# A change to a kernel

A Trainium2 kernel in raw Bass. Each change is traced through the code before it is run; then its result is given, and at the end why.

## The kernel

This version passes the check below. Parts that the changes do not touch are left out, as marked.

~~~python
from contextlib import ExitStack
import numpy as np
import concourse.bass as bass
from concourse import mybir
ALU = mybir.AluOpType
ACT = mybir.ActivationFunctionType
AX = mybir.AxisListType
F32 = mybir.dt.float32
BF16 = mybir.dt.bfloat16
I32 = mybir.dt.int32
F16 = mybir.dt.float16
U8 = mybir.dt.uint8
F8 = mybir.dt.float8e4
P = 128
D = 128
BANK = 512
# ... lines 17 to 22 left out
class Shapes:
    def __init__(self, n_nodes, n_edges):
        self.N, self.E = n_nodes, n_edges
        self.NP = 125
        self.NB = n_nodes // self.NP
        self.EP = 125
        self.TG = 5
        self.NG = n_edges // (self.EP * self.TG)
        self.NT = self.NG * self.TG
        assert self.NP * self.NB == n_nodes and self.NT * self.EP == n_edges and self.NG % 2 == 1
        self.CH = -(-n_nodes // BANK)
        self.NBC = 4
        self.NC = -(-self.NB // self.NBC)
        self.MARGIN = 30
        self.node_end = [min(n_nodes, (c + 1) * self.NBC * self.NP) for c in range(self.NC)]
        def last(per):
            groups = -(-n_edges // per)
            return [groups - 1 if e == n_nodes else
# ... lines 41 to 50 stand in the diff
        self.DT = 2
        self.build_group = last(self.EP * self.DT)
        self.DG = self.NT // self.DT
        self.GB = self.DG + 1
        self.DW = 20
        self.NX = 27
        self.A_COLS = 12 * self.NB
        self.B_FROM = 5 * self.NB
# ... lines 59 to 68 stand in the diff
                if max(lo, self.cols(c)[0]) < min(hi, self.node_end[c])]
    def blocks(self, c):
        return range(c * self.NBC, min(self.NB, (c + 1) * self.NBC))
class Plan:
    LEAD = 5
    PARTS = 3
    RATE = 2.3
    AFTER = 9
    def __init__(self, s):
        self.GB = s.GB
# ... lines 79 to 93 left out
        for n, e in enumerate(ends):
# ... lines 95 to 118 left out
    def put(self, name, slot, i):
        self.at.setdefault((name, slot), []).append(i)
# ... lines 121 to 128 left out
    def dense(self, s):
        ends, slot, budget = [], 0, 0.0
        for n in range(LAYERS * s.NC):
            lo, hi = s.cols(n % s.NC)
            cost = (hi - lo) / (s.NBC * s.NP)
            if n < s.NC:
                slot, budget = (slot, budget) if slot > s.build_group[n] + 1 else (s.build_group[n] + 2, 0.0)
            for b in range(s.NB):
                for i in range(self.PARTS):
# ... lines 138 to 141 left out
                    self.units.setdefault(slot, []).append((n, b, i))
            ends.append(slot)
        return ends
RING = 10
SB_RING = 5
PS_RING = 2
def carve(base, offset, dims, dt):
    size = {F32: 4, I32: 4, F16: 2, BF16: 2, U8: 1}[dt]
    n = size
    for d in dims:
        n *= d
    v = base[:, offset:offset + n]
    if dt != U8:
        v = v.bitcast(dt)
    if len(dims) == 2:
        v = v.rearrange("p (a b) -> p a b", b=dims[1])
    if len(dims) == 3:
        v = v.rearrange("p (a b c) -> p a b c", b=dims[1], c=dims[2])
    return v, offset + -(-n // 32) * 32
def fast_path(nc, s, t, table, counts, inv, outT, spill):
    plan = Plan(s)
    NC, NB, NP, EP, GB, NT, N = s.NC, s.NB, s.NP, s.EP, s.GB, s.NT, s.N
    T, G, W, FT = s.FTG, s.FG, s.W, s.FT
    U, KEPT = 5, 3
    EVEN = NP + NP % 2
    KEYS = s.A_COLS + s.DW * NB - s.B_FROM
    CHUNK = s.NBC * NP
# ... lines 169 to 177 stand in the diff
        def sb(name, shape, dt=F32):
            k[name] = ctx.enter_context(nc.sbuf_tensor("f_" + name, shape, dt))
            return k[name]
        ps = ctx.enter_context(nc.psum_tensor("f_ps", [P, 8 * BANK], F32))
        ident, mean, cent = sb("ident", [P, P]), sb("mean", [P, P]), sb("cent", [P, P])
        weights = {n: sb(n, [P, D]) for n in SAGE + GINE}
        col = {n: sb(n, [P, 1]) for n in ("b1", "b2", "b3", "bu1", "bu2", "eps1", "epsln")}
        be1, unit = sb("be1", [P, D]), sb("unit", [P, 1])
        be2, be2rest, be2parts = sb("be2", [P, D]), sb("be2rest", [P, D]), sb("be2parts", [P, 3, D], BF16)
        ones = sb("ones", [P, P], BF16)
        src_idx = sb("src_idx", [P, NT], I32)
        table_idx = sb("table_idx", [P, FT], I32)
        group_ends = sb("group_ends", [1, 2, G], I32)
        first, last = sb("first", [1, NT], I32), sb("last", [1, NT], I32)
        key, low = sb("key", [P, NT]), sb("low", [P, NT])
        dst_abs = sb("dst_abs", [P, FT])
        next_key = sb("next_key", [P, NT], F16)
        iota = sb("iota", [P, CHUNK], F16)
# ... lines 196 to 199 left out
        c25 = sb("c25", [P, N], U8)
        flag = sb("flag", [P, 4])
        adj = sb("adj", [P, NB, -(-(N + s.DW) // 4) * 4], U8)
        flat = adj[:, :, :].rearrange("p b n -> p (b n)")
        region = sb("region", [P, 19968], U8)[:, :]
        keys, o = carve(region, 0, (U, KEYS), F16)
        lows, o = carve(region, o, (U, s.DT, P), F16)
        nexts, o = carve(region, o, (s.DG, NB), F16)
        iota_i, _ = carve(region, 0, (CHUNK,), I32)
# ... lines 209 to 214 stand in the diff
        quot, o = carve(early, o, (NT,), F32)
        tmp, o = carve(early, o, (3, NT), F32)
# ... lines 217 to 223 stand in the diff
        viol, o = carve(flat, o, (4 * NT + 2 * G,), F32)
        bound, o = carve(flat, o, (2, G), F32)
        rstdT, o = carve(flat, o, (N,), F32)
        dst_tile, o = carve(flat, o, (FT,), I32)
        uT = rcntT
        x_rows = parts[:, 3:6, :, :].rearrange("p a b d -> p (a b d)")[:, 0:2 * NB * D].bitcast(F32).rearrange(
            "p (b d) -> p b d", d=D)
        stats = sb("stats", [P, NB, 6])
        moments = sb("moments", [P, NB, 2])
        std0, shift0 = sb("std0", [P, NB]), sb("shift0", [P, NB])
        cinv, rstd = sb("cinv", [P, NB]), sb("rstd", [P, NB])
        sem = semaphores(nc, ctx, "f_")
# ... lines 236 to 248 left out
        dense_done, agg_kept, mixed, active, x2_ready = (sem("dense_done"), sem("agg_kept"), sem("mixed"),
                                                         sem("active"), sem("x2_ready"))
        count_out = sem("count_out")
        count_in = [sem(f"count_in{i}") for i in range(2)]
        counted, clipped, rcnt_ready, inv_out = sem("counted"), sem("clipped"), sem("rcnt_ready"), sem("inv_out")
        rcnt_in = [sem(f"rcnt_in{i}") for i in range(2)]
        rstd_out, rstd_in, h_scaled = sem("rstd_out"), sem("rstd_in"), sem("h_scaled")
        rows_mixed, rows_kept = sem("rows_mixed"), sem("rows_kept")
        rows_out = [sem(f"rows_out{i}") for i in range(2)]
# ... lines 258 to 263 stand in the diff
            sem("node_added"), sem("stored"))
        tile_in, dst_tile_in, abs_ready = sem("tile_in"), sem("dst_tile_in"), sem("abs_ready")
        order_in, checked, flagged, be2_ready = sem("order_in"), sem("checked"), sem("flagged"), sem("be2_ready")
        def build_ps(g):
            return (g % KEPT) * BANK
        def dense_ps(n):
            return (3 + n % 2) * BANK
        O_PS, T_PS, COUNT_PS = 5 * BANK, 6 * BANK, 7 * BANK
        CENT_PS, VAR_PS = 7 * BANK, 6 * BANK
        def rows_ps(q):
            return (q % 2) * BANK
        def width(c):
            lo, hi = s.cols(c)
            return hi - lo
        def at(a, c):
            lo, hi = s.cols(c)
            return a[:, lo:hi]
# ... lines 281 to 286 left out
        def in_nodes(a, c):
            lo, hi = s.cols(c)
            return a[lo:hi]
        def part(l, i, c):
            b = s.blocks(c)
            return parts[0:NP, (l % 2) * 3 + i, b[0]:b[-1] + 1, :].rearrange("p b d -> p (b d)")
        def rest_rows(j):
            return rest[0:NP, j % 2, 0:len(s.blocks(j % NC)) * D]
        def t_rows(c):
            return ps[0:NP, T_PS:T_PS + len(s.blocks(c)) * D]
        def z_ps(g, j):
            o = (g % ZS) * BANK + j * D
            return ps[:, o:o + D]
        def z_group(g):
# ... lines 301 to 307 stand in the diff
        def node_ps(c, i):
            o = i * BANK if c == NC - 1 else (ZS + AG + i) * BANK
            return ps[:, o:o + width(c)]
        def node_due(g, offset):
            return [c for c in range(NC) if s.node_group[c] + offset == g]
        block = ctx.enter_context(nc.Block())
        @block.sync
        def _(sp):
            sp.dma_start(src_idx[0:EP, :], t["src_pt"]).then_inc(idx_in, 16)
# ... lines 317 to 331 left out
            for n in SAGE:
                sp.dma_start(weights[n][:, :], t["L0_gnn_" + n + "T"]).then_inc(sage_in, 16)
            sp.dma_start(xT[:, :], t["xT"]).then_inc(xT_in, 16)
            sp.wait_ge(eye, 5)
            for q in range(NC):
                lo, hi = s.cols(q)
                sp.wait_ge(kept, s.build_group[q] + 1)
                sp.dma_start(counts[:, lo:hi].rearrange("(a b) n -> a b n", a=1),
                             adj[P - 1:P, :, lo:hi]).then_inc(count_out, 16)
                sp.wait_ge(count_out, 16 * (q + 1))
                sp.dma_start(c25[0:NB, lo:hi], counts[:, lo:hi]).then_inc(count_in[q % 2], 16)
# ... lines 343 to 349 left out
            sp.dma_start(table_idx[:, :], t["src_tiles"]).then_inc(tile_in, 16)
            sp.dma_start(group_ends[:, :, :].rearrange("a b g -> a (b g)"), t["group_ends"]).then_inc(tile_in, 16)
            sp.wait_ge(summed, GB)
            for g in range(EA):
                sp.dma_start(ea[:, g, 0:s.tiles(g) * P], edge_columns(g)).then_inc(ea_in[g], 16)
            for c in range(NC):
                b = s.blocks(c)
                sp.wait_ge(rows_kept, c + 1)
                sp.dma_start(table[b[0] * NP:(b[-1] + 1) * NP, :].rearrange("(b p) d -> p b d", p=NP),
                             grows[0:NP, c % 2, 0:len(b) * D].rearrange("p (b d) -> p b d", d=D)
# ... lines 360 to 367 left out
            for g in range(END):
                if EA <= g < G:
                    sp.wait_ge(z_ready, g - EA + 1)
                    sp.dma_start(ea[:, g % EA, 0:s.tiles(g) * P], edge_columns(g)).then_inc(ea_in[g % EA], 16)
                for c in node_due(g, STORE):
# ... lines 373 to 376 left out
        def _(pool):
            pool.iota(iota_i[:, :], pattern=[[1, CHUNK]], base=0, channel_multiplier=0).then_inc(chain, 1)
# ... lines 379 to 381 left out
            pool.tensor_copy(iota[:, :], iota_i[:, :]).then_inc(made, 1)
# ... lines 383 to 390 left out
            pool.tensor_tensor(cent[:, :], ident[:, :], mean[:, :], ALU.subtract).then_inc(eye, 1)
            pool.memset(ones[:, :], 1.0).then_inc(eye, 1)
            pool.memset(c25[:, :], 0).then_inc(eye, 1)
            for j in range(LAYERS * NC):
                l, c = j // NC, j % NC
                if l == 0:
                    pool.wait_ge(high, j + 1)
                    pool.tensor_tensor(rest_rows(j), h_rows(c), part(0, 0, c), ALU.subtract).then_inc(rest0, 1)
# ... lines 399 to 401 left out
                pool.tensor_copy(part(l, 1, c), rest_rows(j)).then_inc(mid, 1)
                pool.wait_ge(mid, j + 1)
                pool.tensor_tensor(part(l, 2, c), rest_rows(j), part(l, 1, c), ALU.subtract).then_inc(lowest, 1)
            pool.wait_ge(rows_out[0], 16 * ((NC + 1) // 2))
            pool.wait_ge(rows_out[1], 16 * (NC // 2))
            pool.wait_ge(tile_in, 32)
            for g in range(G):
                for j in range(s.tiles(g)):
                    if j == 0 and g >= RW:
# ... lines 411 to 417 stand in the diff
            n = [0]
            def step(ins):
                n[0] += 1
                ins.then_inc(keyed, 1)
                dve.wait_ge(keyed, n[0])
            def edge_keys(a, b):
                src, dst = src_idx[0:EP, a:b], dst_idx[0:EP, a:b]
                t0, t1, t2, q = tmp[0:EP, 0, a:b], tmp[0:EP, 1, a:b], tmp[0:EP, 2, a:b], quot[0:EP, a:b]
                step(dve.tensor_scalar(t0, src, -float(NP // 2), 1.0 / NP, ALU.add, ALU.mult))
                step(dve.tensor_scalar(t1, t0, ROUND, None, ALU.add))
                step(dve.tensor_scalar(q, t1, ROUND, None, ALU.subtract))
                step(dve.scalar_tensor_tensor(out=low[0:EP, a:b], in0=q, scalar=-float(NP), in1=src, op0=ALU.mult,
                                              op1=ALU.add))
                dve.wait_ge(dst_in, 32)
                step(dve.tensor_tensor(t0, dst, firsts[0:EP, 0, a:b], ALU.subtract))
                step(dve.scalar_tensor_tensor(out=key[0:EP, a:b], in0=t0, scalar=float(NB), in1=q, op0=ALU.mult,
                                              op1=ALU.add))
                step(dve.tensor_tensor(t1, dst, firsts[0:EP, 1, a:b], ALU.subtract))
                step(dve.scalar_tensor_tensor(out=t2, in0=t1, scalar=float(NB), in1=q, op0=ALU.mult, op1=ALU.add))
# ... lines 437 to 443 left out
            def invert0():
# ... lines 445 to 447 left out
                dve.scalar_tensor_tensor(out=shift0[0:NP, :], in0=moments[0:NP, :, 0], scalar=-1.0, in1=std0[0:NP, :],
                                         op0=ALU.mult, op1=ALU.mult).then_inc(scaled0, 1)
            def key_onehots(g):
# ... lines 451 to 453 left out
                if g == s.DG:
                    dve.tensor_scalar(keys[0:EP, slot, 0:s.DW * NB], iota[0:EP, 0:s.DW * NB], key[0:EP, tt:tt + 1],
                                      None, ALU.is_equal)
                else:
                    dve.tensor_scalar(keys[0:EP, slot, 0:s.A_COLS], iota[0:EP, 0:s.A_COLS], key[0:EP, tt:tt + 1],
                                      None, ALU.is_equal)
                    dve.tensor_scalar(keys[0:EP, slot, s.A_COLS:KEYS], iota[0:EP, s.B_FROM:s.DW * NB],
                                      key[0:EP, tt + 1:tt + 2], None, ALU.is_equal)
                    dve.tensor_scalar(lows[0:EP, slot, 1, 0:EVEN], iota[0:EP, 0:EVEN], low[0:EP, tt + 1:tt + 2],
                                      None, ALU.is_equal)
                dve.tensor_scalar(lows[0:EP, slot, 0, 0:EVEN], iota[0:EP, 0:EVEN], low[0:EP, tt:tt + 1],
                                  None, ALU.is_equal).then_inc(onehots, 1)
            def next_onehots(i):
                a, b = i * s.NX, min(s.DG, (i + 1) * s.NX)
                wide = [EP, b - a, NB]
                dve.tensor_tensor(
                    nexts[0:EP, a:b, :],
                    iota[0:EP, 0:NB].rearrange("p (a b) -> p a b", a=1).to_broadcast(wide),
                    next_key[0:EP, 2 * a + 1:2 * b:2].rearrange("p (g a) -> p g a", a=1).to_broadcast(wide),
                    ALU.is_equal).then_inc(nexts_in, 1)
# ... lines 474 to 476 left out
            def split_rest(j):
# ... lines 478 to 480 left out
                dve.tensor_tensor(rest_rows(j), t_rows(c), part(l, 0, c), ALU.subtract).then_inc(rest_ready, 1)
# ... lines 482 to 490 left out
            def mean_rows(i):
# ... lines 492 to 500 left out
                dve.tensor_tensor(work[:, i % 2, 0:width(c)], ps[:, dense_ps(i):dense_ps(i) + width(c)], at(rcntT, c),
                                  ALU.mult).then_inc(agg_kept, 1)
            def add_residual(c):
# ... lines 504 to 507 left out
                dve.scalar_tensor_tensor(out=at(xT, c), in0=ps[:, O_PS:O_PS + width(c)], scalar=col["b3"][:, 0:1],
                                         in1=at(xT, c), op0=ALU.add, op1=ALU.add).then_inc(x2_ready, 1)
            def keep_rows(c):
# ... lines 511 to 514 left out
                for i, b in enumerate(s.blocks(c)):
                    ins = dve.scalar_tensor_tensor(
                        out=grows[0:NP, c % 2, i * D:(i + 1) * D],
                        in0=ps[0:NP, rows_ps(c) + i * D:rows_ps(c) + (i + 1) * D], scalar=rstd[0:NP, b:b + 1],
                        in1=be1[0:NP, :], op0=ALU.mult, op1=ALU.add)
# ... lines 520 to 546 left out
            dve.tensor_scalar(col["eps1"][:, :], col["eps1"][:, :], 1.0, None, ALU.add).then_inc(be2_ready, 1)
            dve.tensor_scalar(be2[:, :], be2[:, :], 1.0 / UNIT, None, ALU.mult).then_inc(be2_ready, 1)
            dve.wait_ge(be2_ready, 2)
            dve.tensor_copy(be2parts[:, 0, :], be2[:, :]).then_inc(be2_ready, 1)
            dve.wait_ge(be2_ready, 3)
            dve.tensor_tensor(be2rest[:, :], be2[:, :], be2parts[:, 0, :], ALU.subtract).then_inc(be2_ready, 1)
            dve.wait_ge(be2_ready, 4)
            dve.tensor_copy(be2parts[:, 1, :], be2rest[:, :]).then_inc(be2_ready, 1)
            dve.wait_ge(be2_ready, 5)
            dve.tensor_tensor(be2parts[:, 2, :], be2rest[:, :], be2parts[:, 1, :], ALU.subtract).then_inc(be2_ready, 1)
            def window_onehots(g):
                lo, hi = s.window[g]
# ... lines 559 to 567 stand in the diff
                dve.scalar_tensor_tensor(out=at(uT, c), in0=at(hT, c), scalar=col["eps1"][:, 0:1], in1=at(rstdT, c),
                                         op0=ALU.mult, op1=ALU.mult).then_inc(h_scaled, 1)
            def node_sum(c):
                dve.wait_ge(node_mixed, c + 1)
                dve.wait_ge(h_scaled, c + 1)
                dve.tensor_tensor(at(uT, c), at(uT, c), node_ps(c, 0), ALU.add).then_inc(node_summed, 1)
            def node_add(c):
                dve.wait_ge(down_mixed, c + 1)
                dve.scalar_tensor_tensor(out=at(xT, c), in0=node_ps(c, 0), scalar=col["bu2"][:, 0:1], in1=at(xT, c),
                                         op0=ALU.add, op1=ALU.add).then_inc(node_added, 1)
            def check_input():
# ... lines 579 to 581 left out
                n_at = [0]
                def more(count):
                    n_at[0] += count
                    return viol[0:1, n_at[0] - count:n_at[0]]
                def over(a, gap, b):
                    dve.scalar_tensor_tensor(out=more(a.shape[-1]), in0=a, scalar=float(gap), in1=b, op0=ALU.subtract,
                                             op1=ALU.is_gt).then_inc(checked, 1)
                over(L2, s.A_COLS // NB - 1, F2)
                over(F2[:, 0:DG], -float(s.B_FROM // NB), FB)
                over(LB, s.DW - 1, F2[:, 0:DG])
# ... lines 592 to 604 stand in the diff
                for i, limit, op in small:
                    dve.tensor_scalar(more(1), F[:, i:i + 1], limit, None, op).then_inc(checked, 1)
                dve.wait_ge(checked, 8 + len(small))
                dve.memset(flag[:, :], 0.0).then_inc(flagged, 1)
                dve.wait_ge(flagged, 3)
                dve.tensor_reduce(flag[0:1, 0:1], viol[0:1, 0:n_at[0]], AX.X, ALU.max).then_inc(flagged, 1)
                dve.wait_ge(order_in, 32)
                dve.tensor_tensor(order_gt[0:EP, :], order[0:EP, 0, :], order[0:EP, 1, :], ALU.is_gt
                                  ).then_inc(flagged, 1)
                dve.wait_ge(flagged, 5)
                dve.tensor_reduce(flag[0:EP, 1:2], order_gt[0:EP, :], AX.X, ALU.max).then_inc(flagged, 1)
                dve.tensor_reduce(flag[0:NB, 2:3], c25[0:NB, :], AX.X, ALU.max).then_inc(flagged, 1)
                dve.wait_ge(flagged, 7)
                dve.tensor_scalar(flag[0:NB, 2:3], flag[0:NB, 2:3], 15.5, None, ALU.is_gt).then_inc(flagged, 1)
                dve.wait_ge(flagged, 8)
                dve.tensor_reduce(flag[:, 3:4], flag[:, 0:3], AX.X, ALU.max).then_inc(flagged, 1)
            def keep_flag():
                dve.wait_ge(flagged, 10)
                dve.tensor_scalar(spill[0:1, 0:1], ps[0:1, 7 * BANK:7 * BANK + 1], 0.5, None,
                                  ALU.is_gt).then_inc(flagged, 1)
# ... lines 625 to 627 left out
            dve.tensor_copy(dst_abs[:, :], dst_tile[:, :]).then_inc(abs_ready, 1)
            dve.wait_ge(abs_ready, 1)
            for g in range(OH_AHEAD):
                window_onehots(g)
            check_input()
            for g in range(END):
                if g == 2:
                    keep_flag()
                if 3 <= g < 3 + NC:
                    node_scale(g - 3)
                for c in node_due(g, SUM):
# ... lines 639 to 649 stand in the diff
                    dve.tensor_tensor(pre[:, g % PR, 0:w], z_group(g), rows[:, g % RW, 0:w],
                                      ALU.add).then_inc(pre_ready, 1)
            dve.wait_ge(flagged, 11)
        @block.scalar
        def _(act):
            act.wait_ge(idx_in, 16)
            act.wait_ge(dst_in, 32)
            act.dma_start(x_rows[0:NP, 0:HALF, :], t["x"][0:HALF * NP, :].rearrange("(b p) d -> p b d", p=NP)
                          ).then_inc(x_in[0], 16)
# ... lines 659 to 662 left out
            def keep_block(g):
# ... lines 664 to 668 left out
                act.copy(adj[:, :, bass.ds(base, s.DW)],
# ... lines 670 to 690 left out
            def split_high(j):
# ... lines 692 to 700 left out
                act.copy(part(l, 0, c), t_rows(c) if l else h_rows(c)).then_inc(high, 1)
            def keep_turned(c):
                nb = len(s.blocks(c))
                act.wait_ge(turned, c + 1)
                act.copy(at(hT, c).rearrange("f (b p) -> f b p", p=NP),
# ... lines 706 to 713 left out
            for slot in range(plan.slots):
# ... lines 715 to 719 left out
                    normalise0(b)
                for c in plan.due("square", slot):
                    square(c)
                for c in plan.due("std", slot):
                    root(c)
                for i in plan.due("relu", slot):
                    activate(i)
                for j in plan.due("high", slot):
                    split_high(j)
# ... lines 729 to 734 stand in the diff
                        act.wait_ge(node_mixed, c - 1)
                    act.copy(aT[:, c % 2, 0:width(c)], agg_ps(c, *s.cols(c))).then_inc(taken, 1)
# ... lines 737 to 748 stand in the diff
            pe.wait_ge(made, 3)
            def sum_group(g):
                o, slot = build_ps(g), g % U
                if g >= KEPT:
                    pe.wait_ge(kept, g - KEPT + 1)
                pe.wait_ge(onehots, g + 1)
                wide = s.DW * NB if g == s.DG else s.A_COLS
                pe.matmul(ps[:, o:o + wide], lows[0:EP, slot, 0, :], keys[0:EP, slot, 0:wide], start=True,
                          stop=g == 0, skip_group_check=True)
                if g:
                    pe.wait_ge(nexts_in, (g - 1) // s.NX + 1)
                    ins = pe.matmul(ps[:, o:o + NB], lows[0:EP, (g - 1) % U, 1, :], nexts[0:EP, g - 1, :], start=False,
                                    stop=False, skip_group_check=True)
                if g < s.DG:
                    ins = pe.matmul(ps[:, o + s.B_FROM:o + s.DW * NB], lows[0:EP, slot, 1, :],
                                    keys[0:EP, slot, s.A_COLS:KEYS], start=False, stop=True, skip_group_check=True)
# ... lines 765 to 771 left out
            def variance(c):
                lo, hi = s.cols(c)
                pe.wait_ge(squared, c + 1)
                for b in s.blocks(c):
                    ins = pe.matmul(ps[0:NP, VAR_PS + b:VAR_PS + b + 1], late[:, c % 2, b * NP - lo:(b + 1) * NP - lo],
                                    mean[:, 0:1], start=True, stop=True)
                ins.then_inc(var_ready, 1)
            def turn(j):
# ... lines 780 to 788 left out
                for i, b in enumerate(s.blocks(c)):
# ... lines 790 to 796 left out
            def count(q):
                lo, hi = s.cols(q)
                pe.wait_ge(count_in[q % 2], 16 * (q // 2 + 1))
                if q >= DIRECT:
                    pe.wait_ge(clipped, q)
                    pe.matmul(ps[:, COUNT_PS:COUNT_PS + width(q)], ones[:, :], c25[:, lo:hi].bitcast(F8), start=True,
# ... lines 803 to 808 left out
            def mix_layer(i):
# ... lines 810 to 820 left out
                pe.matmul(o, weights[f"W{l + 1}l"][:, :], work[:, i % 2, 0:width(c)], start=True, stop=False)
                pe.matmul(o, weights[f"W{l + 1}r"][:, :], at(hT, c), start=False, stop=True).then_inc(mixed, 1)
            def mix_rows(c):
# ... lines 824 to 829 left out
                for i, b in enumerate(s.blocks(c)):
# ... lines 831 to 834 left out
            def dense_unit(i, b, p):
                l, c = i // NC, i % NC
                lo, hi = s.cols(c)
# ... lines 838 to 844 left out
                ins = pe.matmul(ps[:, dense_ps(i):dense_ps(i) + width(c)], parts[0:NP, (l % 2) * 3 + p, b, :],
                                adj[0:NP, b, lo:hi].bitcast(F8), start=b == 0 and p == 0,
# ... lines 847 to 866 left out
            def mix(g):
                pe.wait_ge(ea_in[g % EA], 16 * (g // EA + 1))
                if g >= ZS:
                    pe.wait_ge(pre_ready, g - ZS + 1)
                else:
                    pe.wait_ge(rows_kept, NC)
                for j in range(s.tiles(g)):
                    ins = pe.matmul(z_ps(g, j), ea[:, g % EA, j * P:(j + 1) * P], weights["We1"][:, :], start=True,
                                    stop=True)
                ins.then_inc(z_ready, 1)
            def node_mix(c):
                lo, hi = s.cols(c)
                pe.wait_ge(taken, c + 1)
                if c == NC - 1:
                    pe.wait_ge(pre_ready, G)
                elif c:
                    pe.wait_ge(node_added, c)
                else:
                    pe.wait_ge(flagged, 11)
                pe.matmul(node_ps(c, 0), weights["We2"][:, :], aT[:, c % 2, 0:hi - lo], start=True, stop=False)
                for i in range(3):
                    ins = pe.matmul(node_ps(c, 0), be2parts[:, i, :], c25[:, lo:hi].bitcast(F8), start=False,
# ... lines 889 to 898 left out
            for g in range(END):
                if g + AHEAD < G:
                    mix(g + AHEAD)
                if g == 0:
                    pe.wait_ge(flagged, 9)
                    pe.matmul(ps[0:1, 7 * BANK:7 * BANK + 1], flag[:, 3:4], unit[:, 0:1],
                              start=True, stop=True).then_inc(flagged, 1)
                for c in node_due(g, MIX):
                    node_mix(c)
                for c in node_due(g, UP):
                    node_up(c)
                for c in node_due(g, DOWN):
# ... lines 911 to 926 stand in the diff
    def sem(name):
        taken.append(nc.alloc_semaphore(prefix + name))
        return taken[-1]
    def clear():
        nc.clear_and_free_semaphores(taken)
        nc.all_engine_barrier()
    ctx.callback(clear)
    return sem
def chunk(s, c):
    return min(BANK, s.N - c * BANK)
def layer_norm(nc, s, k, name):
    with ExitStack() as ctx:
        st = ctx.enter_context(nc.sbuf_tensor(name + "_st", [P, 4, s.NB], F32))
        sq = ctx.enter_context(nc.sbuf_tensor(name + "_sq", [P, s.NB, D], F32))
        sem = semaphores(nc, ctx, name)
# ... lines 942 to 949 left out
        def _(dve):
# ... lines 951 to 955 left out
            step(dve.tensor_reduce(st[0:s.NP, 0, :], x, AX.X, ALU.add))
            step(dve.tensor_scalar(st[0:s.NP, 1, :], st[0:s.NP, 0, :], 1.0 / D, None, ALU.mult))
            step(dve.tensor_tensor(h, x, bc(1), ALU.subtract))
            step(dve.tensor_tensor(q, h, h, ALU.mult))
            step(dve.tensor_reduce(st[0:s.NP, 2, :], q, AX.X, ALU.add))
            step(dve.tensor_scalar(st[0:s.NP, 3, :], st[0:s.NP, 2, :], 1.0 / D, EPS_LN, ALU.mult, ALU.add))
            dve.wait_ge(rt, 1)
            step(dve.reciprocal(st[0:s.NP, 1, :], st[0:s.NP, 0, :]))
            step(dve.tensor_tensor(q, h, bc(1), ALU.mult))
# ... lines 965 to 969 left out
def turn_rows(nc, s, k, table, weight, name):
    with ExitStack() as ctx:
        sem = semaphores(nc, ctx, name)
# ... lines 973 to 1011 left out
        def _(sp):
            src = k["hn"][0:s.NP, :].rearrange("p (b d) -> p b d", d=D)
            if weight:
                src = g[0:s.NP, :, :]
                sp.wait_ge(out_ready, nch)
            sp.dma_start(table.rearrange("(b p) d -> p b d", p=s.NP), src).then_inc(stored, 16)
            sp.wait_ge(stored, 16)
def zero_sums(nc, s, k, n):
    with ExitStack() as ctx:
        block = ctx.enter_context(nc.Block())
        @block.tensor
        def _(pe):
            for c in range(n):
                pe.matmul(k["ps"][:, c * BANK:(c + 1) * BANK], k["zeros"][:, 0:P], k["zeros"][:, :],
                          start=True, stop=False, skip_group_check=True)
# ... lines 1027 to 1045 left out
def edge_pass(nc, s, t, k, table, kind, chunks, name):
    first, n_ch = chunks
    W = sum(chunk(s, first + c) for c in range(n_ch))
    gine, sage = kind == "gine", kind == "sage"
    R, Z = SB_RING, PS_RING
    LEAD = RING - 1
    TC = s.TG + 1
    dst = k["dst_abs"]
    with ExitStack() as ctx:
        def sb(n, shape, dt=F32):
            return ctx.enter_context(nc.sbuf_tensor(name + n, shape, dt))
        sem = semaphores(nc, ctx, name)
        onehot = sb("_oh", [P, W])
        oh_ready, agg_done = sem("_oh_ready"), sem("_agg_done")
        if kind != "count":
# ... lines 1061 to 1063 left out
            gathered = [sem(f"_gathered{j}") for j in range(RING)]
        if gine:
            ea = sb("_ea", [P, 2, s.TG * s.EP])
            pre = sb("_pre", [P, R, D])
            msg = sb("_msg", [P, R, D])
            ea_in = [sem(f"_ea_in{h}") for h in range(2)]
            z_ready, pre_ready, msg_ready = sem("_z_ready"), sem("_pre_ready"), sem("_msg_ready")
# ... lines 1071 to 1073 left out
        if kind != "count":
            @block.gpsimd
            def _(pool):
                def step(i, j):
                    pool.wait_ge(slot_ready, i * RING + j + 1)
                    pool.sem_inc(started, 1)
                    pool.indirect_dma_start(
                        out=rows[0:s.EP, j, :], out_offset=None, in_=table,
                        in_offset=bass.IndirectOffsetOnAxis(ap=slot_idx[0:s.EP, j:j + 1], axis=0),
                    ).then_inc(gathered[j], 16)
                tile_loop(pool, s, step)
        if gine:
            @block.sync
            def _(sp):
                def load(i, h):
                    g = i * 2 + h
                    sp.wait_ge(z_ready, g * s.TG + 1)
                    sp.dma_start(ea[:, h, :], t["edge_attr_T"][:, bass.ds(g * s.TG * s.EP, s.TG * s.EP)]).then_inc(ea_in[h], 16)
# ... lines 1092 to 1096 left out
        def _(dve):
            dve.sem_inc(oh_ready, 1)
            if gine:
                dve.sem_inc(pre_ready, R)
            if kind != "count":
                dve.tensor_copy(slot_idx[0:s.EP, 0:LEAD], k["src_idx"][0:s.EP, 0:LEAD]).then_inc(slot_ready, LEAD)
            def step(i, j):
                tt = i * RING + j
                dve.wait_ge(agg_done, tt + 1)
                for c in range(n_ch):
                    w = chunk(s, first + c)
                    ins = dve.tensor_scalar(onehot[0:s.EP, c * BANK:c * BANK + w], k["iota"][0:s.EP, 0:w],
                                            float((first + c) * BANK), dst[0:s.EP, bass.ds(tt, 1)],
                                            ALU.add, ALU.is_equal)
                ins.then_inc(oh_ready, 1)
                if kind != "count":
                    q = (j + LEAD) % RING
                    dve.tensor_copy(slot_idx[0:s.EP, q:q + 1],
                                    k["src_idx"][0:s.EP, bass.ds(tt + LEAD, 1)]).then_inc(slot_ready, 1)
                if gine:
                    dve.wait_ge(z_ready, tt + 1 + TC)
                    dve.wait_ge(gathered[j], (i + 1) * 16)
                    dve.wait_ge(msg_ready, tt + 1)
                    dve.tensor_tensor(pre[0:s.EP, j % R, :], z_ps(j), rows[0:s.EP, j, :],
                                      ALU.add).then_inc(pre_ready, 1)
            tile_loop(dve, s, step)
        if gine:
            @block.scalar
            def _(act):
                act.sem_inc(msg_ready, R)
                def step(i, j):
                    tt = i * RING + j
                    act.wait_ge(pre_ready, tt + 1 + R)
                    act.wait_ge(agg_done, tt + 1)
                    act.activation(msg[0:s.EP, j % R, :], pre[0:s.EP, j % R, :], ACT.Gelu).then_inc(msg_ready, 1)
                tile_loop(act, s, step)
        @block.tensor
        def _(pe):
            pe.sem_inc(agg_done, 1)
            if gine:
                pe.sem_inc(z_ready, TC)
            def mix(i, j):
# ... lines 1139 to 1141 left out
                pe.wait_ge(pre_ready, tt + 1 + R - Z)
                pe.matmul(z_ps(j), ea[:, j // s.TG, (j % s.TG) * s.EP:(j % s.TG + 1) * s.EP], k["We1"][:, :],
                          start=True, stop=True).then_inc(z_ready, 1)
            def step(i, j):
# ... lines 1146 to 1151 left out
                if gine:
                    pe.wait_ge(msg_ready, tt + 1 + R)
                    message = msg[0:s.EP, j % R, :]
                elif sage:
                    pe.wait_ge(gathered[j], (i + 1) * 16)
# ... lines 1157 to 1159 left out
                for c in range(n_ch):
                    w = chunk(s, first + c)
                    ins = pe.matmul(k["ps"][:, c * BANK:c * BANK + w], message, onehot[0:s.EP, c * BANK:c * BANK + w],
                                    start=False, stop=False, skip_group_check=True)
                ins.then_inc(agg_done, 1)
# ... lines 1165 to 1179 left out
def sage_nodes(nc, s, k, table, layer):
    last = layer == 3
    with ExitStack() as ctx:
        sem = semaphores(nc, ctx, f"nodes{layer}_")
# ... lines 1184 to 1191 left out
        def _(dve):
            for c in range(s.CH):
                dve.tensor_tensor(cols("aT", c), cols("aT", c), cols("rcntT", c), ALU.mult).then_inc(mean_ready, 1)
            for q in range(nq):
                nb = min(per, s.NB - q * per)
                dve.wait_ge(turned, q + 1)
                src = k["ps"][0:s.NP, q * BANK:q * BANK + nb * D]
                dve.tensor_copy(k["hn"][0:s.NP, q * BANK:q * BANK + nb * D], src).then_inc(rows_ready, 1)
        @block.tensor
        def _(pe):
            for c in range(s.CH):
                pe.wait_ge(mean_ready, c + 1)
                pe.matmul(cols("ps", c), k[f"W{layer}l"][:, :], cols("aT", c), start=True, stop=False)
                pe.matmul(cols("ps", c), k[f"W{layer}r"][:, :], cols("hT", c), start=False, stop=True).then_inc(mixed, 1)
# ... lines 1206 to 1222 left out
def residual(nc, s, k):
    with ExitStack() as ctx:
        block = ctx.enter_context(nc.Block())
        @block.vector
        def _(dve):
            dve.tensor_tensor(k["x"][0:s.NP, :], k["x"][0:s.NP, :], k["hn"][0:s.NP, :], ALU.add)
def gine_nodes(nc, s, k, outT):
    with ExitStack() as ctx:
        sem = semaphores(nc, ctx, "gine_nodes_")
# ... lines 1232 to 1240 left out
        def _(dve):
            for c in range(s.CH):
                dve.wait_ge(msg_mixed, c + 1)
                dve.scalar_tensor_tensor(out=cols("rcntT", c), in0=cols("hT", c), scalar=k["eps1"][:, 0:1],
                                         in1=cols("ps", c), op0=ALU.mult, op1=ALU.add).then_inc(u_ready, 1)
            for q in range(nq):
                w = min(per, s.NB - q * per) * D
                dve.wait_ge(y_mixed, q + 1)
                dve.tensor_tensor(k["x"][0:s.NP, q * BANK:q * BANK + w], k["x"][0:s.NP, q * BANK:q * BANK + w],
                                  k["ps"][0:s.NP, q * BANK:q * BANK + w], ALU.add).then_inc(y_ready, 1)
# ... lines 1251 to 1279 left out
        def _(act):
            for c in range(s.CH):
                act.wait_ge(v_mixed, c + 1)
                act.activation(cols("hT", c), cols("ps", c), ACT.Gelu, bias=k["bu1"][:, 0:1]).then_inc(v_ready, 1)
# ... lines 1284 to 1288 left out
def load_general(nc, s, t, k):
    names = ([(n, "L0_gnn_" + n + "T") for n in SAGE] + [(n, "L1_gnn_" + n) for n in GINE])
    with ExitStack() as ctx:
        sem = semaphores(nc, ctx)
# ... lines 1293 to 1313 left out
        def _(pool):
            pool.iota(iota_i[:, :], pattern=[[1, BANK]], base=0, channel_multiplier=0).then_inc(made, 1)
# ... lines 1316 to 1321 left out
            pool.tensor_copy(k["iota"][:, :], iota_i[:, :])
        @block.vector
        def _(dve):
            dve.memset(k["src_idx"][:, :], 0).then_inc(ready, 1)
            dve.wait_ge(loaded, 16 * (11 + len(names)))
            dve.tensor_copy(k["dst_abs"][0:s.EP, :], dst_i[0:s.EP, :])
            dve.tensor_scalar(k["eps1"][:, :], k["eps1"][:, :], 1.0, None, ALU.add)
def general_path(nc, s, t, table, outT):
    with ExitStack() as ctx:
# ... lines 1331 to 1334 left out
        k["ps"] = ctx.enter_context(nc.psum_tensor("ps", [P, 8 * BANK], F32))
        tensors(ident=([P, P], F32), hn=([P, s.NB * D], F32), eps1=([P, 1], F32), ones=([P, P], F32),
                src_idx=([P, s.NT + RING], I32), dst_abs=([P, s.NT], F32), iota=([P, BANK], F32),
# ... lines 1338 to 1374 left out
def layouts(inputs):
    a = {n: np.ascontiguousarray(v) for n, v in inputs.items()}
    src, dst = a.pop("src"), a.pop("dst")
    ea = a.pop("edge_attr_128")
    tiles = np.arange(dst.size // 125)
    a["xT"] = a["x"].T
    a["src_pt"], a["dst_pt"] = src.reshape(-1, 125).T, dst.reshape(-1, 125).T
    a["firsts"] = np.stack([dst[tiles // 2 * 250], dst[np.minimum((tiles + 1) // 2 * 250, dst.size - 1)]]).reshape(-1)
    a["tile_first"], a["tile_last"] = dst[None, 0::125], dst[None, 124::125]
    a["dst_rows"] = dst.reshape(125, -1)
# ... lines 1385 to 1394 stand in the diff
INPUTS = ("x", "src", "dst", "edge_attr_128", "L0_gnn_W1l", "L0_gnn_b1", "L0_gnn_W1r", "L0_gnn_W2l", "L0_gnn_b2",
          "L0_gnn_W2r", "L0_gnn_W3l", "L0_gnn_b3", "L0_gnn_W3r", "L1_gnn_We1", "L1_gnn_be1", "L1_gnn_We2",
          "L1_gnn_be2", "L1_gnn_Wu1", "L1_gnn_bu1", "L1_gnn_Wu2", "L1_gnn_bu2", "L1_gnn_eps")
def kernel(**inputs):
    import concourse.bacc as bacc
    from concourse.bass_utils import run_bass_kernel_spmd
    nc = bacc.Bacc("TRN2", target_bir_lowering=False, num_devices=1)
    arrays, t = {}, {}
    for name, a in layouts({n: inputs[n] for n in INPUTS}).items():
        arrays["in_" + name] = a
        t[name] = nc.dram_tensor("in_" + name, a.shape, mybir.dt.from_np(a.dtype), kind="ExternalInput").ap()
# ... lines 1406 to 1408 left out
    return np.ascontiguousarray(r.results[0]["out"].T)
~~~

## The check

Each version is built for the chip and then run in the instruction-level simulator with its race detector on. The run must end, and the outputs must be finite and agree with the reference within bounds. A version can fail by a data race, a semaphore race, a deadlock, NaN or inf, wrong values, a read of memory that it has not written, or a refusal by the build. The simulator fills memory that was never written with NaN and refuses most reads of bytes that still belong to an earlier tile. The race detector takes semaphore waits and drains, with what follows from them, as order. Queue order serves between TensorE's matmuls and transposes, except in the row-tile case below; on another engine it does not order a compute instruction's write after an earlier compute instruction's read, whatever the distance. It also counts as data races, when nothing orders them, two engines on one PSUM bank and 32-partition quadrant, reads included; two matmuls from different row tiles of one tiling mode into one bank and quadrant; and two Pool instructions in which different Q7 cores both read or both write the same 16 partitions, the cores being counted from each operand's start partition. A wait on an engine's compute instruction covers its earlier compute instructions. Most reads of SBUF or PSUM bytes last written under another tensor's name are refused, padding included.

## Change 1, to the kernel above

~~~diff
--- before.py
+++ after.py
@@ -41,10 +41,9 @@
                     min(groups - 1, -(-(e + self.MARGIN) * n_edges // (n_nodes * per)) - 1) for e in self.node_end]
         self.FT = -(-n_edges // P)
         self.FTG = 4
-        self.FG = -(-(self.FT - 1) // self.FTG) + 1
+        self.FG = -(-self.FT // self.FTG)
         self.SLOPE = P * self.FTG * n_nodes / n_edges
-        self.LAST = (self.FT - 1) * P * n_nodes / n_edges
-        self.window = [(max(0, int(min(g * self.SLOPE, self.LAST)) - self.MARGIN - 1),
+        self.window = [(max(0, int(g * self.SLOPE) - self.MARGIN - 1),
                         min(n_nodes, int((g + 1) * self.SLOPE) + self.MARGIN + 3)) for g in range(self.FG)]
         self.W = max(hi - lo for lo, hi in self.window)
         self.node_group = [max(g for g in range(self.FG) if self.window[g][0] < e) for e in self.node_end]
@@ -59,10 +58,8 @@
         assert self.NT % self.DT == 1 and self.DW * self.NB <= BANK
     def cols(self, c):
         return c * self.NBC * self.NP, self.node_end[c]
-    def tile(self, g):
-        return min(g * self.FTG, self.FT - 1) if g < self.FG else self.FT
     def tiles(self, g):
-        return self.tile(g + 1) - self.tile(g)
+        return min(self.FTG, self.FT - g * self.FTG)
     def pieces(self, g):
         lo, hi = self.window[g]
         return [(c, max(lo, self.cols(c)[0]), min(hi, self.node_end[c])) for c in range(self.NC)
@@ -169,9 +166,10 @@
     HALF = 3 * s.NBC
     DIRECT = s.NC - 2
     HEAD = s.DT * s.NX
-    EA, RW, ZS, PR, MS, OH, AG = 5, 6, 4, 3, 5, 5, 2
+    EA, RW, ZS, PR, MS, OH, AG = 5, 6, 4, 3, 2, 5, 2
+    MP = 4
     AHEAD, OH_AHEAD = 3, 2
-    TAKE, MIX, SUM, UP, ACTIVE, DOWN, ADD, STORE = 1, 2, 2, 2, 2, 3, 3, 9
+    TAKE, MIX, SUM, UP, ACTIVE, DOWN, ADD, STORE = 1, 2, 3, 3, 3, 4, 5, 9
     END = G + STORE + 1
     with ExitStack() as ctx:
         k = {}
@@ -209,6 +207,7 @@
         ea, o = carve(region, 0, (EA, T * P), F32)
         late, o = carve(region, o, (2, CHUNK), F32)
         grows, o = carve(region, o, (2, s.NBC * D), F32)
+        msg_rest = grows
         early = rcntT[:, :].bitcast(U8)
         dst_idx, o = carve(early, 0, (NT,), I32)
         firsts, o = carve(early, o, (2, NT), I32)
@@ -217,7 +216,9 @@
         rows, o = carve(flat, 0, (RW, T * D), F32)
         pre, o = carve(flat, o, (PR, T * D), F32)
         msg, o = carve(flat, o, (MS, T * D), F32)
-        onehot, o = carve(flat, o, (OH, T, W), F32)
+        onehot, o = carve(flat, o, (OH * T, W), BF16)
+        onehot_end, o = carve(flat, o, (T, W), F32)
+        msg_parts, o = carve(flat, o, (MP * 3, T * D), BF16)
         aT, o = carve(flat, o, (2, CHUNK), F32)
         order, o = carve(flat, o, (2, NT), I32)
         order_gt, o = carve(flat, o, (NT,), F32)
@@ -258,6 +259,7 @@
         ea_in = [sem(f"ea_in{i}") for i in range(EA)]
         gathered = [sem(f"gathered{i}") for i in range(RW)]
         z_ready, pre_ready, msg_ready = sem("z_ready"), sem("pre_ready"), sem("msg_ready")
+        left_ready, mid_ready, low_ready = sem("left_ready"), sem("mid_ready"), sem("low_ready")
         oh_ready, agg_done, taken = sem("oh_ready"), sem("agg_done"), sem("taken")
         node_mixed, node_summed, up_mixed, up_active, down_mixed, node_added, stored = (
             sem("node_mixed"), sem("node_summed"), sem("up_mixed"), sem("up_active"), sem("down_mixed"),
@@ -301,7 +303,13 @@
             o = (g % ZS) * BANK
             return ps[:, o:o + s.tiles(g) * D]
         def edge_columns(g):
-            return t["edge_attr_T"][:, s.tile(g) * P:s.tile(g + 1) * P]
+            return t["edge_attr_T"][:, g * T * P:(g * T + s.tiles(g)) * P]
+        def msg_part(g, i):
+            return msg_parts[:, (g % MP) * 3 + i, 0:s.tiles(g) * D]
+        def msg_left(g):
+            return msg_rest[:, g % 2, 0:s.tiles(g) * D]
+        def onehot_tile(g, j):
+            return onehot_end[:, j, :] if g == G - 1 else onehot[:, (g % OH) * T + j, :]
         def agg_ps(c, lo, hi):
             o = (ZS + c % AG) * BANK - s.cols(c)[0]
             return ps[:, o + lo:o + hi]
@@ -411,7 +419,7 @@
                         pool.wait_ge(pre_ready, g - RW + 1)
                     pool.indirect_dma_start(
                         out=rows[:, g % RW, j * D:(j + 1) * D], out_offset=None, in_=table,
-                        in_offset=bass.IndirectOffsetOnAxis(ap=table_idx[:, s.tile(g) + j:s.tile(g) + j + 1], axis=0),
+                        in_offset=bass.IndirectOffsetOnAxis(ap=table_idx[:, g * T + j:g * T + j + 1], axis=0),
                     ).then_inc(gathered[g % RW], 16)
         @block.vector
         def _(dve):
@@ -559,9 +567,16 @@
                 if g >= OH:
                     dve.wait_ge(agg_done, g - OH + 1)
                 for j in range(s.tiles(g)):
-                    ins = dve.tensor_scalar(onehot[:, g % OH, j, 0:hi - lo], iota[:, 0:hi - lo], float(lo),
-                                            dst_abs[:, s.tile(g) + j:s.tile(g) + j + 1], ALU.add, ALU.is_equal)
+                    ins = dve.tensor_scalar(onehot_tile(g, j)[:, 0:hi - lo], iota[:, 0:hi - lo], float(lo),
+                                            dst_abs[:, g * T + j:g * T + j + 1], ALU.add, ALU.is_equal)
                 ins.then_inc(oh_ready, 1)
+            def leave_high(g):
+                dve.wait_ge(msg_ready, g + 1)
+                dve.tensor_tensor(msg_left(g), msg[:, g % MS, 0:s.tiles(g) * D], msg_part(g, 0), ALU.subtract
+                                  ).then_inc(left_ready, 1)
+            def leave_mid(g):
+                dve.wait_ge(mid_ready, g + 1)
+                dve.tensor_tensor(msg_part(g, 2), msg_left(g), msg_part(g, 1), ALU.subtract).then_inc(low_ready, 1)
             def node_scale(c):
                 if c == 0:
                     dve.wait_ge(rstd_in, 16)
@@ -592,13 +607,13 @@
                 over(L2[:, 0:DG], -1.0, F2[:, 1:DG + 1])
                 over(F2[:, 1:DG + 1], s.DW, F2[:, 0:DG])
                 over(F, -1.0, L)
-                dve.tensor_scalar(bound[0:1, 0, :], iota[0:1, 0:G], s.SLOPE, s.LAST, ALU.mult, ALU.min
-                                  ).then_inc(flagged, 1)
+                dve.tensor_scalar(bound[0:1, 0, :], iota[0:1, 0:G], s.SLOPE, -float(s.MARGIN), ALU.mult,
+                                  ALU.add).then_inc(flagged, 1)
                 dve.tensor_scalar(bound[0:1, 1, :], iota[0:1, 0:G], s.SLOPE, s.SLOPE + s.MARGIN, ALU.mult,
                                   ALU.add).then_inc(flagged, 1)
                 dve.wait_ge(flagged, 2)
                 dve.wait_ge(tile_in, 32)
-                over(bound[0:1, 0, :], s.MARGIN, group_ends[0:1, 0, :])
+                over(bound[0:1, 0, :], 0.0, group_ends[0:1, 0, :])
                 over(group_ends[0:1, 1, :], 0.0, bound[0:1, 1, :])
                 small = [(0, 0.0, ALU.is_gt), (NT - 1, float(N - s.DW), ALU.is_lt)]
                 small += [(s.DT * (g + 1), float(e), ALU.is_lt) for e, g in zip(s.node_end, s.build_group) if g + 1 < GB]
@@ -639,11 +654,15 @@
                     node_sum(c)
                 for c in node_due(g, ADD):
                     node_add(c)
+                if 1 <= g < G:
+                    leave_high(g - 1)
+                if g + OH_AHEAD < G:
+                    window_onehots(g + OH_AHEAD)
+                if 1 <= g < G:
+                    leave_mid(g - 1)
                 if g < G:
-                    if g + OH_AHEAD < G:
-                        window_onehots(g + OH_AHEAD)
                     dve.wait_ge(z_ready, g + 1)
-                    dve.wait_ge(gathered[g % RW], 16 * sum(s.tiles(h) for h in range(g % RW, g + 1, RW)))
+                    dve.wait_ge(gathered[g % RW], 16 * (T * (g // RW) + s.tiles(g)))
                     if g >= PR:
                         dve.wait_ge(msg_ready, g - PR + 1)
                     w = s.tiles(g) * D
@@ -729,6 +748,17 @@
                 for c in plan.due("keep", slot):
                     keep_turned(c)
             for g in range(END):
+                if 1 <= g < G:
+                    act.wait_ge(left_ready, g)
+                    act.copy(msg_part(g - 1, 1), msg_left(g - 1)).then_inc(mid_ready, 1)
+                if g < G:
+                    act.wait_ge(pre_ready, g + 1)
+                    if g >= MP:
+                        act.wait_ge(agg_done, g - MP + 1)
+                    w = s.tiles(g) * D
+                    if g < G - 1:
+                        act.activation(msg_part(g, 0), pre[:, g % PR, 0:w], ACT.Gelu)
+                    act.activation(msg[:, g % MS, 0:w], pre[:, g % PR, 0:w], ACT.Gelu).then_inc(msg_ready, 1)
                 for c in node_due(g, TAKE):
                     act.wait_ge(agg_done, s.node_group[c] + 1)
                     if c >= 2:
@@ -737,12 +767,6 @@
                 for c in node_due(g, ACTIVE):
                     act.wait_ge(up_mixed, c + 1)
                     act.activation(at(hT, c), node_ps(c, 1), ACT.Gelu, bias=col["bu1"][:, 0:1]).then_inc(up_active, 1)
-                if g < G:
-                    act.wait_ge(pre_ready, g + 1)
-                    if g >= MS:
-                        act.wait_ge(agg_done, g - MS + 1)
-                    w = s.tiles(g) * D
-                    act.activation(msg[:, g % MS, 0:w], pre[:, g % PR, 0:w], ACT.Gelu).then_inc(msg_ready, 1)
         @block.tensor
         def _(pe):
             pe.wait_ge(eye, 4)
@@ -911,16 +935,23 @@
                     node_down(c)
                 if g < G:
                     pe.wait_ge(oh_ready, g + 1)
-                    pe.wait_ge(msg_ready, g + 1)
+                    if g < G - 1:
+                        pe.wait_ge(low_ready, g + 1)
+                    else:
+                        pe.wait_ge(msg_ready, g + 1)
                     for c, lo, hi in s.pieces(g):
                         at_lo = lo - s.window[g][0]
                         opens = g == 0 or not any(p[0] == c for p in s.pieces(g - 1))
                         if opens and c >= AG:
                             pe.wait_ge(taken, c - AG + 1)
                         for j in range(s.tiles(g)):
-                            ins = pe.matmul(agg_ps(c, lo, hi), msg[:, g % MS, j * D:(j + 1) * D],
-                                            onehot[:, g % OH, j, at_lo:at_lo + hi - lo], start=opens and j == 0,
-                                            stop=g == s.node_group[c] and j == s.tiles(g) - 1, skip_group_check=True)
+                            summands = [msg_part(g, i) for i in range(3)] if g < G - 1 else [msg[:, g % MS, :]]
+                            for i, m in enumerate(summands):
+                                ins = pe.matmul(agg_ps(c, lo, hi), m[:, j * D:(j + 1) * D],
+                                                onehot_tile(g, j)[:, at_lo:at_lo + hi - lo],
+                                                start=opens and j == 0 and i == 0,
+                                                stop=g == s.node_group[c] and j == s.tiles(g) - 1
+                                                and i == len(summands) - 1, skip_group_check=True)
                     ins.then_inc(agg_done, 1)
 def semaphores(nc, ctx, prefix=""):
     taken = []
@@ -1385,10 +1416,10 @@
     a["dst_next"] = np.concatenate([dst[1:], dst[-1:]]).reshape(125, -1)
     pad = -dst.size % P
     a["edge_attr_T"] = np.pad(ea.T, ((0, 0), (0, pad)))
-    a["src_tiles"] = np.concatenate([src, np.arange(pad, dtype=src.dtype)]).reshape(-1, P).T
+    a["src_tiles"] = np.pad(src, (0, pad)).reshape(-1, P).T
     a["dst_tiles"] = np.pad(dst, (0, pad), constant_values=-1).reshape(-1, P).T
-    starts = np.append(np.arange(0, dst.size - P, 4 * P), dst.size // P * P)
-    a["group_ends"] = dst[np.concatenate([starts, starts[1:] - 1, [dst.size - 1]])][None]
+    group = 4 * P
+    a["group_ends"] = np.concatenate([dst[0::group], dst[group - 1::group], dst[-1:]])[None]
     for n in SAGE:
         a["L0_gnn_" + n + "T"] = a.pop("L0_gnn_" + n).T
     return {n: np.ascontiguousarray(v) for n, v in a.items()}
~~~

### Trace

**Step 1. Hunks in order.**
- `Shapes`: `FG = ceil(FT/4)`; `LAST` is gone; the window low edge is `int(g*SLOPE)-31`. `tile` is removed, and `tiles(g) = min(4, FT-4g)`.
- Constants: `MS` 5→2, `MP = 4`, and SUM/UP/ACTIVE/DOWN/ADD become 3/3/3/4/5.
- `msg_rest = grows`, in `region`.
- `flat` carve: bf16 `onehot`, fp32 `onehot_end`, bf16 `msg_parts`.
- Three semaphores: `left_ready`, `mid_ready`, `low_ready`.
- Helpers for the edge columns, parts, remainder and one-hots.
- Pool index columns become `g*T+j`.
- DVE: `leave_high`, `leave_mid`, new bounds, new loop order, new `gathered` count.
- ACT: a mid copy and two Gelus, placed ahead of TAKE and ACTIVE.
- PE: three bf16 summands, or one fp32 in the last group.
- `layouts`: padded sources and `group_ends`.

**Step 2. Group arithmetic.** E is an odd multiple of 625, hence odd. `ceil(ceil(E/128)/4) = ceil(E/512) = G`. `dst[0::512]` has G entries, `dst[511::512]` has G-1 and `dst[-1:]` one, which gives 2G for `[1, 2, G]`. The length matches. Only the last group can be short, so `16 * (T * (g // RW) + s.tiles(g))` equals the gathers on slot `g % 6`: g=0 gives 64, g=6 gives 128, and a last group of r tiles adds 16r. `edge_columns(G-1)` ends at FT*128, the padded width.

Padding rows gather row 0, which is finite and written. Their dst is -1, and `iota + lo == -1` is never true for lo ≥ 0, so they add zero.

**Step 3. Windows.** Does the runtime check match the compiled window? The low test flags `g*SLOPE-30 > first dst`, while the window starts at `int(g*SLOPE)-31`, which is lower. The high test permits `(g+1)*SLOPE+30`, and the window ends at `int(..)+33`, exclusive. Both are covered. The last window reaches N because G*SLOPE ≥ N. The `flagged` total is unchanged, and so are the `checked` increments.

**Step 4. Space.** `flat` changes: msg 10240→4096, parts +12288, one-hots 80W→56W. Growth is about 6144-24W, a few KiB. N and E are not printed. From NB ≤ 25 and the other carves, N is near 3000 to 3125 and E near 50000, so W is near 95 and the use is about 71 KB against 72 to 79 KB for `flat`. The exact sum cannot be formed from printed lines; it appears to fit, but some risk stays. `msg_rest` needs 2 x 512 fp32, exactly the dims of `grows`.

**Step 5. `grows` reuse.** Who reads it last? SP's DMAs to `table`, counted by `rows_out`. Pool waits for both `rows_out` totals before its first gather. DVE waits on `gathered[0]` at g=0, before `leave_high(0)` at g=1 writes `msg_left(0)`. The DMA reads are ordered before the write. The tensor name is `region` throughout.

**Step 6. First trips.**
- g=0: DVE writes pre(0), pre_ready=1. ACT writes part(0,0), then msg(0), msg_ready=1.
- g=1: DVE waits msg_ready 1 and writes left(0). ACT waits left_ready 1 and writes part(0,1), mid_ready=1. DVE builds one-hots 3, waits mid_ready 1 and writes part(0,2), low_ready=1. PE can then aggregate group 0.

`leave_high` reads part(0,0), whose activation has no increment. The msg activation after it on ACT carries one, and a wait on it covers the earlier instruction. `leave_mid` reads DVE's own left(0); ACT's `left_ready` wait followed by `mid_ready` proves that write complete.

**Step 7. Middle trip, g=10.**
- msg(10) uses slot 0, last msg(8), read by `leave_high(8)` (left_ready 9). ACT has waited left_ready 10.
- part(10,0) uses slot 2, last group 6; ACT waits agg_done 7, which follows PE's reads of group 6.
- part(9,1), copied at g=10, replaces group 5's. ACT waited agg_done 6 at g=9. DVE's read in `leave_mid(5)` finished too, since PE waited low_ready 6.
- part(9,2) by DVE follows mid_ready 10, which ACT raises after that same agg_done 6.
- left(9) uses slot 1, read by DVE in `leave_mid(7)` at g=8. This is a same-queue write after read, so is it ordered? DVE waits msg_ready 10, and ACT raised that after pre_ready 10. The pre(9) instruction was issued after `leave_mid(7)`, so waiting on it covers that read. ACT's read of left(7) is covered by mid_ready 8.
- pre(10) uses slot 1, last pre(7); msg_ready 8 covers both activations that read it.
- onehot(12) uses slot 2, last group 7; DVE waits agg_done 8.

**Step 8. Last trips.** At g=G-1 DVE handles group G-2 and PE receives its low_ready. Group G-1 uses `msg` and `onehot_end`, waiting msg_ready G and oh_ready G. `onehot_end` is written once. msg slot `(G-1)%2` was read as group G-3, ordered by left_ready G-1. No remainder for G-1 is required.

**Step 9. Cycles.** PE at g waits low_ready g+1, which comes from DVE's trip g+1, so PE runs one trip tighter. DVE at g+1 may first need `node_sum` (due ng+3=g+1): its node_mix was issued by PE at ng+2=g, before the aggregation wait. `node_add` at ng+5 needs the down matmul at ng+4=g, also issued before that wait. With the old offsets SUM=MIX this would have closed a cycle; the new ones open it. One-hots g+3 need agg_done g-1, already reached.

ACT at trip g may wait on up_mixed (ng+3=g), issued in PE's trip g before aggregation. That matmul needs DVE's node_sum in trip g, which stands before `leave_high`. TAKE at ng+1 needs agg_done g from PE's previous trip. node_down at ng+4 needs ACT's trip g-1. The final chunk's mix waits pre_ready G, at PE trip G+1, which is available. Its add falls at G+4, inside END=G+10. The bodies of `node_up` and `node_down` are partly omitted.

**Step 10. PSUM and operand rules.** Per chunk, start is set only at j=0, i=0 of the opening group. Later summands find the bits set on the same columns and add; new columns find clear bits and overwrite. Each matmul has operands of one width (bf16/bf16 or fp32/fp32), moving width below 512, fp32 output. The three parts carry nearly all of the fp32 mantissa and 0/1 is exact in bf16, so values hold. Node banks 6/7, or 0/1 for the last chunk, stay apart from aggregation banks 4/5. DVE's two SBUF inputs start at partition 0. bf16 writes go to SBUF only, on even addresses.

**Step 11. Weighing.** No fault was found. The riskiest access is the rewrite of `msg_left` over DVE's own earlier read. It is closed by `dve.wait_ge(msg_ready, g + 1)` through ACT's `act.wait_ge(pre_ready, g + 1)`. Remaining doubt lies in the `flat` total and the omitted node code. The forecast is that the version passes.

Verdict before the run: it passes the check (chance of passing: 82 in 100).

### Result

The version passed the check. It also gave the right result on a Trainium2 chip.

## Why change 1 passed

A near version deadlocked:

~~~text
DeadlockException: Deadlock detected!
simulate(): machine quiescent with 43 timeline(s) still parked — deadlock:
  core 0 I-12112: parked on SemWait { wait: SyncWait { sync_type: semaphore, id: 172, ant_name: Some("f_low_ready"), wait_mode: sem_ge_imm, wait_value: Some(18), wait_reg: None }, receive_overhead_ns: 29 }
  core 0 I-1
~~~

From that version to this one:

~~~diff
--- before.py
+++ after.py
@@ -749,12 +749,4 @@
                     keep_turned(c)
             for g in range(END):
-                for c in node_due(g, TAKE):
-                    act.wait_ge(agg_done, s.node_group[c] + 1)
-                    if c >= 2:
-                        act.wait_ge(node_mixed, c - 1)
-                    act.copy(aT[:, c % 2, 0:width(c)], agg_ps(c, *s.cols(c))).then_inc(taken, 1)
-                for c in node_due(g, ACTIVE):
-                    act.wait_ge(up_mixed, c + 1)
-                    act.activation(at(hT, c), node_ps(c, 1), ACT.Gelu, bias=col["bu1"][:, 0:1]).then_inc(up_active, 1)
                 if 1 <= g < G:
                     act.wait_ge(left_ready, g)
@@ -768,4 +760,12 @@
                         act.activation(msg_part(g, 0), pre[:, g % PR, 0:w], ACT.Gelu)
                     act.activation(msg[:, g % MS, 0:w], pre[:, g % PR, 0:w], ACT.Gelu).then_inc(msg_ready, 1)
+                for c in node_due(g, TAKE):
+                    act.wait_ge(agg_done, s.node_group[c] + 1)
+                    if c >= 2:
+                        act.wait_ge(node_mixed, c - 1)
+                    act.copy(aT[:, c % 2, 0:width(c)], agg_ps(c, *s.cols(c))).then_inc(taken, 1)
+                for c in node_due(g, ACTIVE):
+                    act.wait_ge(up_mixed, c + 1)
+                    act.activation(at(hT, c), node_ps(c, 1), ACT.Gelu, bias=col["bu1"][:, 0:1]).then_inc(up_active, 1)
         @block.tensor
         def _(pe):
~~~

The easiest break is ACT's order inside one trip. PE's trip g-1 aggregates group g-1 after `pe.wait_ge(low_ready, g + 1)`, here value g. That increment comes from `leave_mid(g-1)` in DVE's trip g, which waits `mid_ready` g. ACT raises `mid_ready` g in trip g, with `act.copy(msg_part(g - 1, 1), msg_left(g - 1)).then_inc(mid_ready, 1)`. TAKE falls in trip `node_group[c] + 1`, so `act.wait_ge(agg_done, s.node_group[c] + 1)` asks for exactly g.

In the passing version the copy stands before TAKE, so the chain runs through. The near version put TAKE first: ACT waits `agg_done` g, PE waits `low_ready` g, DVE waits `mid_ready` g, and ACT's copy is never reached.

The message shows a wait on `f_low_ready` for 18, which is PE's wait at g=17. It fits `node_group[0]` = 17, likely, since N and E are not printed. The other parked waits are cut off, so the ACT and DVE ends come from the code. The deciding rule is in the code: each engine issues its program in order, and a needed increment must not stand behind the wait that depends on it.

The trace in hindsight. The forecast was right. Step 9 decided it, but only partly. "TAKE at ng+1 needs agg_done g from PE's previous trip" is true, yet it stops before `low_ready` g, `mid_ready` g and ACT's own trip g. The placement of the copy ahead of TAKE, noted in step 1, was never used to close the case. Its check of `SUM` against `MIX` found a cycle of the same kind on DVE: with both at 2, DVE waits `node_mixed` before `leave_mid`; not run here. Step 4 rested on a guess at N, E and W, and step 9 on partly omitted `node_up` and `node_down`; the pass settles the space and deadlock doubts for these inputs.

To carry over. When a change splits one engine's work into a chain that returns to it, write out each wait in that engine's trip with its value, and follow it through the other engines to see that the needed increment is issued before the wait, not after it in the same trip.
